# A change to a kernel

A Trainium2 kernel in Tile for eight cores. Each change is traced through the code before it is run; then its result is given, and at the end why.

## The inputs

From the reference program:

~~~python
kernel_name = 'mk_perceiver_d1_seqx_r4_83832b'
~~~

The reference program's inputs, by name, type and shape, before any split over the cores:

~~~text
x: bfloat16 [1, 256, 256]
ctx_1024: bfloat16 [1, 4096, 256]
L0_xattn_Wq: bfloat16 [256, 256]
L0_xattn_bq: bfloat16 [256]
L0_xattn_Wk: bfloat16 [256, 256]
L0_xattn_bk: bfloat16 [256]
L0_xattn_Wv: bfloat16 [256, 256]
L0_xattn_bv: bfloat16 [256]
L0_attn_w_qkv: bfloat16 [256, 768]
L0_attn_ln_w: bfloat16 [256]
L0_attn_w_proj: bfloat16 [256, 256]
L0_ffn_ln_g: bfloat16 [256]
L0_ffn_ln_b: bfloat16 [256]
L0_ffn_attn_w: bfloat16 [256, 256]
L0_ffn_attn_b: bfloat16 [256]
L0_ffn_gate_w: bfloat16 [256, 8]
L0_ffn_w1: bfloat16 [8, 256, 1024]
L0_ffn_b1: bfloat16 [8, 1024]
L0_ffn_w2: bfloat16 [8, 1024, 256]
L0_ffn_b2: bfloat16 [8, 256]
L0_ffn_next_w: bfloat16 [256, 256]
L0_ffn_next_b: bfloat16 [256]
~~~

## The kernel

This version passes the check below. Lines that stand in the diff are not repeated here, as marked.

~~~python
import numpy as np
import ml_dtypes
import concourse.bass as bass
from concourse import mybir
BF = mybir.dt.bfloat16
F32 = mybir.dt.float32
ACT = mybir.ActivationFunctionType
# ... lines 8 to 54 stand in the diff
    tab_np, msk_np, off = _tables()
    tab_d = nc.inline_tensor(tab_np, name="ktab")
    msk_d = nc.inline_tensor(msk_np, name="kmsk")
    GROUPS = [list(range(8))]
    with tc.sbuf_pool(name="sb", bufs=1) as sb, tc.psum_pool(name="ps", bufs=8) as ps:
        def T(shape, dt, name):
# ... lines 61 to 158 stand in the diff
            for dc in range(2):
                nc.tensor.matmul(pb[:, cc : cc + 1], wT[:, 1, dc, cc * 128 : cc * 128 + 128], colsb[:, dc : dc + 1], start=dc == 0, stop=dc == 1)
        nc.vector.tensor_scalar(bm[:], pb[:], 1.0 / 16, None, ALU.mult)
# ... lines 162 to 184 stand in the diff
            for ac in range(2):
# ... lines 186 to 350 stand in the diff
        pc = PS([1, 256])
        for a in range(2):
# ... lines 353 to 410 stand in the diff
~~~

## The check

Each version is built for the chip and then run in the instruction-level simulator with its race detector on. The run must end, and the outputs must be finite and agree with the reference within bounds. A version can fail by a data race, a semaphore race, a deadlock, NaN or inf, wrong values, a read of memory that it has not written, or a refusal by the build. The simulator fills memory that was never written with NaN and refuses most reads of bytes that still belong to an earlier tile. Tile gives a tile its slot at its first write; tiles of one tag take their slots in the order in which the code first writes them, while other ready work may be reordered; a deadlock over slots is found when the kernel is built.

## Change 1, to the kernel above

~~~diff
--- before.py
+++ after.py
@@ -8,47 +8,41 @@
 ALU = mybir.AluOpType
 AX = mybir.AxisListType
 def input_shard_spec():
+    eight = ("core_a", "core_b", "hbm")
     return {
-        "ctx_1024": (None, ("core_a", "core_b", "hbm"), None),
-        "L0_ffn_w1": (("core_b", "hbm"), None, None),
-        "L0_ffn_b1": (("core_b", "hbm"), None),
-        "L0_ffn_w2": (("core_b", "hbm"), None, None),
-        "L0_ffn_b2": (("core_b", "hbm"), None),
+        "ctx_1024": (None, eight, None),
+        "L0_ffn_w1": (eight, None, None),
+        "L0_ffn_b1": (eight, None),
+        "L0_ffn_w2": (eight, None, None),
+        "L0_ffn_b2": (eight, None),
     }
 def _tables():
     p = np.arange(128)
     parts = {}
-    parts["ident"] = np.eye(128)
-    comb = np.zeros((128, 98))
-    comb[p, 33 + 2 * (p % 16)] = 1.0
-    parts["comb"] = comb
+    parts["comb"] = np.concatenate(
+        [p[:, None] % 16 == np.arange(32)[None, :], p[:, None] % 16 + 16 == np.arange(32)[None, :]], axis=1
+    ) * 1.0
     parts["hmask"] = (p[:, None] // 16 == np.arange(8)[None, :]) * 0.25
-    parts["bmask"] = (p[:, None] // 32 == np.arange(64)[None, :] // 16) * 1.0
-    parts["perm"] = (p[:, None] == (p[None, :] ^ 16)) * 1.0
-    parts["seli"] = (p[:, None] % 32 == np.arange(32)[None, :]) * 1.0
+    parts["bmask"] = (p[:, None] // 16 == p[None, :] // 16) * 1.0
+    parts["seli"] = (p[:, None] % 16 == np.arange(16)[None, :]) * 1.0
+    parts["nmask"] = (p[:, None] // 16 % 2 == np.arange(2)[None, :]) * 1.0
     b1s = np.zeros((128, 256))
-    for k in range(16):
-        b1s[k, k * 16 : k * 16 + 16] = 1.0
+    for k in range(8):
+        b1s[k, k * 32 : k * 32 + 32] = 1.0
     parts["b1s"] = b1s
-    b2s = np.zeros((128, 32))
-    for k in range(2):
-        b2s[k, k * 16 : k * 16 + 16] = 1.0
-    parts["b2s"] = b2s
     off, cols, o = {}, [], 0
     for k, v in parts.items():
         off[k] = (o, o + v.shape[1])
         cols.append(v)
         o += v.shape[1]
     tab = np.concatenate(cols, axis=1)
-    if tab.shape[1] % 2:
-        tab = np.pad(tab, ((0, 0), (0, 1)))
-    msk = np.zeros((2, 128, 64))
-    i = p % 32
-    l = np.arange(32)
-    for par in range(2):
-        msk[par, :, :32] = np.where(l[None, :] <= i[:, None], 0.0, -1e30)
-        msk[par, :, 32:] = 0.0 if par == 1 else -1e30
-    return tab.astype(ml_dtypes.bfloat16), msk.astype(ml_dtypes.bfloat16), off
+    msk = np.zeros((4, 128, 4, 2, 16))
+    i = p % 16
+    for q in range(4):
+        for r4 in range(4):
+            ok = 16 * r4 + np.arange(16)[None, :] <= 16 * q + i[:, None]
+            msk[q, :, r4, :, :] = np.where(ok, 0.0, -1e30)[:, None, :]
+    return tab.astype(ml_dtypes.bfloat16), msk.reshape(4, 128, 128).astype(ml_dtypes.bfloat16), off
 def kernel(tc, ins, outs):
     nc = tc.nc
     out = outs[0]
@@ -61,98 +55,113 @@
             return sb.tile(shape, dt, name=name)
         def PS(shape, dt=F32, name="pt"):
             return ps.tile(shape, dt, name=name, tag="ps")
+        def wload(eng, t, name):
+            eng.dma_start(out=t, in_=ins[name].rearrange("(k p) c -> p k c", p=128))
+        nc.scalar.preload_act_table_set("natural_log_exp_and_others")
+        wqk = T([128, 2, 2, 256], BF, "wqk")
         x_sb = T([128, 2, 256], BF, "x_sb")
-        nc.sync.dma_start(out=x_sb[:], in_=ins["x"].rearrange("o (p n) c -> (o p) n c", n=2))
-        tab = T([128, tab_np.shape[1]], BF, "tab")
-        wqk = T([128, 2, 2, 256], BF, "wqk")
-        nc.scalar.dma_start(out=wqk[:, 0], in_=ins["L0_xattn_Wq"].rearrange("(k p) c -> p k c", p=128))
-        nc.scalar.dma_start(out=wqk[:, 1], in_=ins["L0_xattn_Wk"].rearrange("(k p) c -> p k c", p=128))
-        nc.sync.dma_start(out=tab[:], in_=tab_d[:, :])
+        xf = ins["x"].rearrange("o s c -> (o s) c")
+        nc.sync.dma_start(out=x_sb[:], in_=xf.rearrange("(n p) c -> p n c", n=2))
+        wload(nc.scalar, wqk[:, 0], "L0_xattn_Wq")
+        wload(nc.sync, wqk[:, 1], "L0_xattn_Wk")
         ctx = T([128, 4, 256], BF, "ctx")
-        nc.sync.dma_start(out=ctx[:], in_=ins["ctx_1024"].rearrange("o (p n) c -> (o p) n c", n=4))
-        wv = T([128, 2, 256], BF, "wv")
-        nc.sync.dma_start(out=wv[:], in_=ins["L0_xattn_Wv"].rearrange("(k p) c -> p k c", p=128))
+        nc.scalar.dma_start(out=ctx[:], in_=ins["ctx_1024"].rearrange("o (p n) c -> (o p) n c", n=4))
+        warm = T([128, 512], BF, "warm")
+        nc.vector.memset(warm[:], 0.0)
+        ones = T([128, 128], BF, "ones")
+        nc.vector.memset(ones[:], 1.0)
+        eps5 = T([128, 1], F32, "eps5")
+        nc.vector.memset(eps5[:], 1e-5)
+        eps6 = T([128, 1], F32, "eps6")
+        nc.vector.memset(eps6[:], 1e-6)
+        eps10 = T([128, 1], F32, "eps10")
+        nc.vector.memset(eps10[:], 1e-10)
+        v = T([128, 4, 257], BF, "v")
+        nc.vector.memset(v[:, :, 256:257], 1.0)
+        identt = T([128, 128], BF, "identt")
+        nc.gpsimd.affine_select(out=identt[:], in_=ones[:], pattern=[[-1, 128]], compare_op=ALU.is_equal, fill=0.0, base=0, channel_multiplier=1)
+        ident = identt[:]
         rows = T([8, 128], BF, "rows")
         for k, nm in enumerate(["L0_xattn_bq", "L0_attn_ln_w", "L0_ffn_ln_g", "L0_ffn_ln_b"]):
             nc.gpsimd.dma_start(out=rows[2 * k : 2 * k + 2, :], in_=ins[nm].rearrange("(a p) -> a p", p=128))
+        wv = T([128, 2, 256], BF, "wv")
+        wload(nc.sync, wv[:], "L0_xattn_Wv")
+        tab = T([128, tab_np.shape[1]], BF, "tab")
+        nc.sync.dma_start(out=tab[:], in_=tab_d[:, :])
         wqkv = T([128, 2, 768], BF, "wqkv")
-        nc.sync.dma_start(out=wqkv[:], in_=ins["L0_attn_w_qkv"].rearrange("(k p) c -> p k c", p=128))
+        wload(nc.sync, wqkv[:], "L0_attn_w_qkv")
+        bvb = T([32, 256], BF, "bvb")
+        nc.gpsimd.dma_start(out=bvb[:], in_=ins["L0_xattn_bv"][:].partition_broadcast(32))
+        pid = nc.sync.partition_id()
+        xg = T([32, 256], BF, "xg")
+        for n in range(2):
+            nc.sync.dma_start(out=xg[16 * n : 16 * n + 16, :], in_=xf[bass.ds(pid * 16 + 128 * n, 16), :])
+        mask = T([128, 128], BF, "mask")
+        nc.sync.dma_start(out=mask[:], in_=msk_d[bass.ds(pid % 4, 1), :, :].rearrange("o p c -> (o p) c"))
         aw = T([128, 2, 256], BF, "aw")
-        nc.sync.dma_start(out=aw[:], in_=ins["L0_ffn_attn_w"].rearrange("(k p) c -> p k c", p=128))
-        bvb = T([64, 256], BF, "bvb")
-        nc.gpsimd.dma_start(out=bvb[:], in_=ins["L0_xattn_bv"][:].partition_broadcast(64))
-        pid = nc.sync.partition_id()
-        xg = T([64, 256], BF, "xg")
-        xf = ins["x"].rearrange("o s c -> (o s) c")
-        nc.sync.dma_start(out=xg[0:32, :], in_=xf[bass.ds(pid * 32, 32), :])
-        sib = pid // 2 * 64 + (1 - pid % 2) * 32
-        nc.sync.dma_start(out=xg[32:64, :], in_=xf[bass.ds(sib, 32), :])
-        mask = T([128, 64], BF, "mask")
-        nc.sync.dma_start(out=mask[:], in_=msk_d[bass.ds(pid % 2, 1), :, :].rearrange("o p c -> (o p) c"))
+        wload(nc.sync, aw[:], "L0_ffn_attn_w")
         wp = T([128, 2, 256], BF, "wp")
-        nc.sync.dma_start(out=wp[:], in_=ins["L0_attn_w_proj"].rearrange("(k p) c -> p k c", p=128))
+        wload(nc.sync, wp[:], "L0_attn_w_proj")
         abr = T([1, 256], BF, "abr")
-        nc.sync.dma_start(out=abr[:], in_=ins["L0_ffn_attn_b"].rearrange("(o c) -> o c", o=1))
-        b1r = T([16, 128], BF, "b1r")
-        nc.sync.dma_start(out=b1r[:], in_=ins["L0_ffn_b1"].rearrange("e (f p) -> (e f) p", p=128))
-        b2r = T([2, 256], BF, "b2r")
-        nc.sync.dma_start(out=b2r[:], in_=ins["L0_ffn_b2"][:, :])
+        nc.gpsimd.dma_start(out=abr[:], in_=ins["L0_ffn_attn_b"].rearrange("(o c) -> o c", o=1))
+        b1r = T([8, 128], BF, "b1r")
+        nc.gpsimd.dma_start(out=b1r[:], in_=ins["L0_ffn_b1"].rearrange("e (f p) -> (e f) p", p=128))
+        b2r = T([1, 256], BF, "b2r")
+        nc.gpsimd.dma_start(out=b2r[:], in_=ins["L0_ffn_b2"][:, :])
         nbr = T([1, 256], BF, "nbr")
-        nc.sync.dma_start(out=nbr[:], in_=ins["L0_ffn_next_b"].rearrange("(o c) -> o c", o=1))
-        w1 = T([128, 2, 2, 1024], BF, "w1")
-        w2 = T([128, 2, 8, 256], BF, "w2")
-        for e in range(2):
-            nc.sync.dma_start(out=w1[:, e], in_=ins["L0_ffn_w1"][e].rearrange("(k p) c -> p k c", p=128))
-        for e in range(2):
-            nc.sync.dma_start(out=w2[:, e], in_=ins["L0_ffn_w2"][e].rearrange("(k p) c -> p k c", p=128))
+        nc.gpsimd.dma_start(out=nbr[:], in_=ins["L0_ffn_next_b"].rearrange("(o c) -> o c", o=1))
+        w1 = T([128, 2, 1024], BF, "w1")
+        nc.sync.dma_start(out=w1[:], in_=ins["L0_ffn_w1"].rearrange("e (k p) c -> p (e k) c", p=128))
+        w2 = T([128, 8, 256], BF, "w2")
         nw = T([128, 2, 256], BF, "nw")
-        nc.sync.dma_start(out=nw[:], in_=ins["L0_ffn_next_w"].rearrange("(k p) c -> p k c", p=128))
         def c_(name, rows_=128):
             a, b = off[name]
             return tab[:rows_, a:b]
-        ident = c_("ident")
-        eps5 = T([128, 1], F32, "eps5")
-        nc.gpsimd.memset(eps5[:], 1e-5)
-        eps6 = T([128, 1], F32, "eps6")
-        nc.gpsimd.memset(eps6[:], 1e-6)
-        eps10 = T([128, 1], F32, "eps10")
-        nc.gpsimd.memset(eps10[:], 1e-10)
-        ones = T([128, 128], BF, "ones")
-        nc.gpsimd.memset(ones[:], 1.0)
-        vbd = T([128, 4, 64], BF, "vbd")
-        nc.gpsimd.memset(vbd[:], 0.0)
+        pw = PS([128, 512])
+        for _ in range(5):
+            nc.tensor.matmul(pw[:], warm[:, 0:128], warm[:], start=True, stop=True)
         def rsqrt(dst, src, eps_t, scale=1.0, n=128):
             nc.scalar.activation(dst, src, ACT.Ln, bias=eps_t[:n, :], scale=scale)
             nc.scalar.activation(dst, dst, ACT.Exp, scale=-0.5)
-        xn = T([128, 2, 256], BF, "xn")
+        xc = T([128, 2, 256], BF, "xc")
         st = T([128, 2, 6], F32, "st")
         mv = T([128, 2, 2], F32, "mv")
-        rs = T([128, 2, 1], F32, "rs")
+        rs = T([128, 2], F32, "rs")
+        dg = T([128, 2, 128], BF, "dg")
         for n in range(2):
             nc.vector.bn_stats(st[:, n], x_sb[:, n])
+        for n in range(2):
             nc.vector.bn_aggr(mv[:, n], st[:, n])
-        rsqrt(rs[:, :, 0], mv[:, :, 1], eps5)
-        for n in range(2):
-            nc.vector.tensor_scalar(xn[:, n], x_sb[:, n], mv[:, n, 0:1], rs[:, n], ALU.subtract, ALU.mult)
+        rsqrt(rs[:], mv[:, :, 1], eps5)
+        for n in range(2):
+            nc.vector.tensor_scalar(xc[:, n], x_sb[:, n], mv[:, n, 0:1], None, ALU.subtract)
+        for n in range(2):
+            nc.vector.tensor_scalar(dg[:, n], ident, rs[:, n : n + 1], None, ALU.mult)
         wT = T([128, 2, 2, 256], BF, "wT")
         for w in range(2):
             pt = PS([128, 2, 256], BF)
             for dc in range(2):
                 for ac in range(2):
                     nc.tensor.transpose(pt[:, dc, ac * 128 : ac * 128 + 128], wqk[:, w, ac, dc * 128 : dc * 128 + 128], ident)
-            (nc.scalar.copy if w == 0 else nc.vector.tensor_copy)(wT[:, w], pt[:])
-        cols = T([128, 8], F32, "cols")
-        colsb = T([128, 8], BF, "colsb")
-        pt = PS([128, 8], BF)
-        nc.tensor.transpose(pt[:], rows[:], ident[:8, :8])
-        nc.vector.tensor_copy(colsb[:], pt[:])
-        nc.vector.tensor_copy(cols[:], pt[:])
+            nc.scalar.copy(wT[:, w], pt[:])
         m_sb = T([128, 2, 256], BF, "m_sb")
         pm = PS([128, 2, 256])
         for ac in range(2):
             for dc in range(2):
                 nc.tensor.matmul(pm[:, ac], wT[:, 0, dc, ac * 128 : ac * 128 + 128], wT[:, 1, dc], start=dc == 0, stop=dc == 1)
         nc.scalar.mul(m_sb[:], pm[:], 1.0 / 16)
+        xT = T([128, 2, 2, 128], BF, "xT")
+        pt = PS([128, 2, 2, 128])
+        for n in range(2):
+            for ac in range(2):
+                nc.tensor.matmul(pt[:, ac, n], xc[:, n, ac * 128 : ac * 128 + 128], dg[:, n], start=True, stop=True)
+        nc.vector.tensor_copy(xT[:], pt[:])
+        cols = T([128, 8], F32, "cols")
+        colsb = T([128, 8], BF, "colsb")
+        ptc = PS([128, 8], BF)
+        nc.tensor.transpose(ptc[:], rows[:], ident[:8, :8])
+        nc.vector.tensor_copy(colsb[:], ptc[:])
+        nc.vector.tensor_copy(cols[:], ptc[:])
         bm = T([128, 2], F32, "bm")
         pb = PS([128, 2])
         for cc in range(2):
@@ -162,23 +171,9 @@
         ctxT = T([128, 2, 4, 128], BF, "ctxT")
         for cc in range(2):
             pt = PS([128, 4, 128], BF)
-            for n in range(4):
-                nc.tensor.transpose(pt[:, n], ctx[:, n, cc * 128 : cc * 128 + 128], ident)
+            for k in range(4):
+                nc.tensor.transpose(pt[:, k], ctx[:, k, cc * 128 : cc * 128 + 128], ident)
             (nc.scalar.copy if cc == 0 else nc.vector.tensor_copy)(ctxT[:, cc], pt[:])
-        v = T([128, 4, 256], BF, "v")
-        for h in range(2):
-            pv = PS([128, 2, 256])
-            for k in range(2):
-                n = 2 * h + k
-                for cc in range(2):
-                    nc.tensor.matmul(pv[:, k], ctxT[:, cc, n], wv[:, cc], start=cc == 0, stop=cc == 1)
-            nc.scalar.copy(v[:, 2 * h : 2 * h + 2], pv[:])
-        xT = T([128, 2, 2, 128], BF, "xT")
-        pt = PS([128, 2, 2, 128], BF)
-        for n in range(2):
-            for ac in range(2):
-                nc.tensor.transpose(pt[:, ac, n], xn[:, n, ac * 128 : ac * 128 + 128], ident)
-        nc.vector.tensor_copy(xT[:], pt[:])
         qk = T([128, 2, 2, 128], BF, "qk")
         pq = PS([128, 2, 256])
         for cc in range(2):
@@ -186,165 +181,186 @@
                 nc.tensor.matmul(pq[:, cc], m_sb[:, ac, cc * 128 : cc * 128 + 128], xT[:, ac], start=ac == 0, stop=ac == 1)
         nc.vector.tensor_scalar(qk[:, 0], pq[:, 0], bm[:, 0:1], None, ALU.add)
         nc.scalar.activation(qk[:, 1], pq[:, 1], ACT.Identity, bias=bm[:, 1:2])
-        nmax = T([128, 2], F32, "nmax")
-        lsum = T([128, 2], F32, "lsum")
-        pexp = T([128, 2, 512], BF, "pexp")
-        pT = T([128, 2, 4, 128], BF, "pT")
+        nmb = T([128, 2], BF, "nmb")
+        sts = []
         for n in range(2):
             s = PS([128, 512])
             for cc in range(2):
                 nc.tensor.matmul(s[:], qk[:, cc, n], ctxT[:, cc], start=cc == 0, stop=cc == 1)
-            nc.vector.tensor_reduce(nmax[:, n : n + 1], s[:], AX.X, ALU.max, negate=True)
-            nc.scalar.activation(pexp[:, n], s[:], ACT.Exp, bias=nmax[:, n : n + 1], accum_out=lsum[:, n : n + 1])
-        nmall = T([128, 8, 2], F32, "nmall")
+            nc.vector.tensor_reduce(nmb[:, n : n + 1], s[:], AX.X, ALU.max, negate=True)
+        for n in range(2):
+            sT = PS([128, 4, 128])
+            sts.append(sT)
+            for k in range(4):
+                for cc in range(2):
+                    nc.tensor.matmul(sT[:, k], ctxT[:, cc, k], qk[:, cc, n], start=k == 0 and cc == 0, stop=False, skip_group_check=True)
+        for h in range(2):
+            pv = PS([128, 2, 256])
+            for k in range(2):
+                for cc in range(2):
+                    nc.tensor.matmul(pv[:, k], ctxT[:, cc, 2 * h + k], wv[:, cc], start=cc == 0, stop=cc == 1)
+            nc.scalar.copy(v[:, 2 * h : 2 * h + 2, 0:256], pv[:])
+        pT = T([128, 2, 4, 128], BF, "pT")
+        for n in range(2):
+            nc.tensor.matmul(sts[n][:], nmb[:, n : n + 1].to_broadcast([128, 128]), ident.unsqueeze(1).to_broadcast([128, 4, 128]), start=False, stop=True, skip_group_check=True)
+            nc.scalar.activation(pT[:, n], sts[n][:], ACT.Exp)
+        nmall = T([128, 8, 2], BF, "nmall")
         with tc.collective(replica_groups=GROUPS, shared_outs=[nmall[:]], sems=1) as cc_:
             (recv,) = cc_.sems
-            inc = cc_.remote_dma_broadcast_einops(nmall[:], nmax[:], remote_sem=recv, repeat="R p f -> S p R f")
+            inc = cc_.remote_dma_broadcast_einops(nmall[:], nmb[:], remote_sem=recv, repeat="R p f -> S p R f")
             cc_.wait_inc(recv, inc, acquire=[nmall[:]])
         ngm = T([128, 2], F32, "ngm")
         nc.vector.tensor_reduce(ngm[:], nmall[:].rearrange("p r n -> p n r"), AX.X, ALU.min)
-        wdf = T([128, 2], F32, "wdf")
-        nc.vector.tensor_sub(wdf[:], ngm[:], nmax[:])
-        stat = T([128, 4], BF, "stat")
-        nc.scalar.activation(stat[:, 0:2], wdf[:], ACT.Exp)
-        wgt = T([128, 4], F32, "wgt")
-        nc.vector.tensor_copy(wgt[:, 0:2], stat[:, 0:2])
-        nc.vector.tensor_mul(stat[:, 2:4], lsum[:], wgt[:, 0:2])
-        psw = PS([128, 4])
-        nc.tensor.matmul(psw[:], c_("perm"), stat[:], start=True, stop=True)
-        pTs = T([128, 2, 4, 128], BF, "pTs")
-        for n in range(2):
-            pt = PS([128, 4, 128], BF)
+        wgt = T([128, 2], F32, "wgt")
+        nc.vector.tensor_sub(wgt[:], ngm[:], nmb[:])
+        nc.scalar.activation(wgt[:], wgt[:], ACT.Exp)
+        obuf = T([128, 2, 258], BF, "obuf")
+        nc.gpsimd.memset(obuf[:, :, 257:258], 0.0)
+        for n in range(2):
+            po = PS([128, 257])
             for k in range(4):
-                nc.tensor.transpose(pt[:, k], pexp[:, n, k * 128 : k * 128 + 128], ident)
-            (nc.scalar.copy if n == 0 else nc.vector.tensor_copy)(pT[:, n], pt[:])
-            sw = pt[:].rearrange("p k (a s r) -> p (k a) s r", s=2, r=16)[:, :, ::-1]
-            (nc.scalar.copy if n == 0 else nc.vector.tensor_copy)(pTs[:, n].rearrange("p k (a s r) -> p (k a) s r", s=2, r=16), sw)
-        obuf = T([128, 4, 258], BF, "obuf")
-        nc.gpsimd.memset(obuf[:, :, 257:258], 0.0)
-        nc.vector.tensor_copy(obuf[:, 0:2, 256], stat[:, 2:4])
-        nc.vector.tensor_copy(wgt[:, 2:4], psw[:, 0:2])
-        nc.vector.tensor_copy(obuf[:, 2:4, 256], psw[:, 2:4])
-        for ab in range(2):
-            po = PS([128, 2, 256])
-            for n in range(2):
-                for k in range(4):
-                    lhs = (pT, pTs)[ab][:, n, k]
-                    nc.tensor.matmul(po[:, n], lhs, v[:, k], start=k == 0, stop=k == 3)
-            j = 2 * ab
-            nc.vector.tensor_scalar(obuf[:, j, 0:256], po[:, 0], wgt[:, j : j + 1], None, ALU.mult)
-            nc.scalar.mul(obuf[:, j + 1, 0:256], po[:, 1], wgt[:, j + 1 : j + 2])
-        rbuf = T([128, 4, 258], BF, "rbuf")
+                nc.tensor.matmul(po[:], pT[:, n, k], v[:, k], start=k == 0, stop=k == 3)
+            if n == 0:
+                nc.vector.tensor_scalar(obuf[:, n, 0:257], po[:], wgt[:, n : n + 1], None, ALU.mult)
+            else:
+                nc.scalar.mul(obuf[:, n, 0:257], po[:], wgt[:, n : n + 1])
+        rbuf = T([128, 2, 258], BF, "rbuf")
         with tc.collective(replica_groups=GROUPS, shared_outs=[rbuf[:]], sems=1) as cc_:
             (recv,) = cc_.sems
             inc = cc_.remote_dma_broadcast_einops(rbuf[:], obuf[:], remote_sem=recv, rearrange="R (S r) b f -> S (R r) b f")
             cc_.wait_inc(recv, inc, acquire=[rbuf[:]])
-        px = PS([64, 257])
+        nc.gpsimd.tensor_copy(w2[0:1, 0, 0:1], rbuf[0:1, 0, 0:1])
+        nc.sync.dma_start(out=w2[:], in_=ins["L0_ffn_w2"].rearrange("e (k p) c -> p (e k) c", p=128))
+        wload(nc.sync, nw[:], "L0_ffn_next_w")
+        px = PS([32, 257])
         ca, _ = off["comb"]
-        for j in range(4):
-            o = 33 - (j // 2 * 32 + j % 2)
-            nc.tensor.matmul(px[:], tab[:, ca + o : ca + o + 64], rbuf[:, j, 0:257], start=j == 0, stop=j == 3)
+        for n in range(2):
+            nc.tensor.matmul(px[:], tab[:, ca + 32 * n : ca + 32 * n + 32], rbuf[:, n, 0:257], start=n == 0, stop=n == 1)
         nc.gpsimd.tensor_add(xg[:], xg[:], bvb[:])
-        rl = T([64, 1], F32, "rl")
+        rl = T([32, 1], F32, "rl")
         nc.vector.reciprocal(rl[:], px[:, 256:257])
-        x1 = T([64, 256], F32, "x1")
+        x1 = T([32, 256], F32, "x1")
         nc.vector.scalar_tensor_tensor(x1[:], px[:, 0:256], rl[:], xg[:], ALU.mult, ALU.add)
-        def stats(src, n, name):
-            s6 = T([n, 6], F32, name + "s6")
-            m2 = T([n, 2], F32, name + "m2")
+        def stats(src, name):
+            s6 = T([32, 6], F32, name + "s6")
+            m2 = T([32, 2], F32, name + "m2")
             nc.vector.bn_stats(s6[:], src)
             nc.vector.bn_aggr(m2[:], s6[:])
             return m2
-        m2 = stats(x1[:], 64, "a")
-        r1 = T([64, 1], F32, "r1")
-        rsqrt(r1[:], m2[:, 1:2], eps5, n=64)
-        x1n = T([64, 256], BF, "x1n")
-        nc.vector.tensor_scalar(x1n[:], x1[:], m2[:, 0:1], r1[:], ALU.subtract, ALU.mult)
+        m2 = stats(x1[:], "a")
+        r1 = T([32, 1], F32, "r1")
+        rsqrt(r1[:], m2[:, 1:2], eps5, n=32)
+        x1c = T([32, 256], BF, "x1c")
+        nc.vector.tensor_scalar(x1c[:], x1[:], m2[:, 0:1], None, ALU.subtract)
+        d1 = T([32, 32], BF, "d1")
+        nc.vector.tensor_scalar(d1[:], ident[:32, :32], r1[:], None, ALU.mult)
         x1b = T([32, 256], BF, "x1b")
-        nc.gpsimd.tensor_copy(x1b[:], x1[0:32, :])
-        pt = PS([128, 2, 64], BF)
+        nc.gpsimd.tensor_copy(x1b[:], x1[:])
+        pt = PS([128, 2, 32])
         for ac in range(2):
-            nc.tensor.transpose(pt[:, ac], x1n[:, ac * 128 : ac * 128 + 128], ident[:64, :64])
-        x1T = T([128, 2, 2, 64], BF, "x1T")
-        nc.vector.tensor_copy(x1T[:, :, 0], pt[:])
-        nc.scalar.copy(x1T[:, :, 1], pt[:])
-        pqk = PS([128, 2, 96])
+            nc.tensor.matmul(pt[:, ac], x1c[:, ac * 128 : ac * 128 + 128], d1[:], start=True, stop=True)
+        x1T = T([128, 2, 32], BF, "x1T")
+        nc.vector.tensor_copy(x1T[:], pt[:])
+        x1Ta = T([128, 2, 8, 32], BF, "x1Ta")
+        with tc.collective(replica_groups=GROUPS, shared_outs=[x1Ta[:]], sems=1) as cc_:
+            (recv,) = cc_.sems
+            inc = cc_.remote_dma_broadcast_einops(x1Ta[:], x1T[:], remote_sem=recv, repeat="R p a t -> S p a R t")
+            cc_.wait_inc(recv, inc, acquire=[x1Ta[:]])
+        pqk = PS([128, 2, 64])
+        for w in (1, 0):
+            for dc in range(2):
+                for ac in range(2):
+                    nc.tensor.matmul(pqk[:, dc, w * 32 : w * 32 + 32], wqkv[:, ac, w * 256 + dc * 128 : w * 256 + dc * 128 + 128], x1T[:, ac], start=ac == 0, stop=ac == 1)
+        sq = T([128, 2, 64], BF, "sq")
+        nc.scalar.activation(sq[:], pqk[:], ACT.Square)
+        pss = PS([128, 64])
+        for dc in range(2):
+            nc.tensor.matmul(pss[:], ones[:], sq[:, dc], start=dc == 0, stop=dc == 1)
+        lss = T([128, 64], F32, "lss")
+        rqk = T([128, 64], BF, "rqk")
+        nc.scalar.activation(lss[:], pss[:], ACT.Ln, bias=eps6[:], scale=1.0 / 256)
+        nc.scalar.activation(rqk[:], lss[:], ACT.Exp, scale=-0.5)
+        krk = T([128, 8, 32], BF, "krk")
+        with tc.collective(replica_groups=GROUPS, shared_outs=[krk[:]], sems=1) as cc_:
+            (recv,) = cc_.sems
+            inc = cc_.remote_dma_broadcast_einops(krk[:], rqk[:, 32:64], remote_sem=recv, repeat="R p t -> S p R t")
+            cc_.wait_inc(recv, inc, acquire=[krk[:]])
+        lw2 = T([128, 2], F32, "lw2")
+        nc.gpsimd.tensor_mul(lw2[:], cols[:, 2:4], cols[:, 2:4])
+        hm = T([128, 2, 8], BF, "hm")
+        for dc in range(2):
+            nc.gpsimd.tensor_scalar(hm[:, dc], c_("hmask"), lw2[:, dc : dc + 1], None, ALU.mult)
+        qn = T([128, 2, 32], BF, "qn")
+        nc.vector.tensor_mul(qn[:], pqk[:, :, 0:32], rqk[:, 0:32].unsqueeze(1).to_broadcast([128, 2, 32]))
+        qbd = T([128, 2, 2, 8, 16], BF, "qbd")
+        for hc in range(2):
+            nc.vector.tensor_mul(
+                qbd[:, hc],
+                qn[:, hc].rearrange("p (n i) -> p n i", n=2).unsqueeze(2).to_broadcast([128, 2, 8, 16]),
+                hm[:, hc].unsqueeze(1).unsqueeze(3).to_broadcast([128, 2, 8, 16]),
+            )
+        nmk = T([128, 2], F32, "nmk")
+        nc.gpsimd.tensor_copy(nmk[:], c_("nmask"))
+        hpe = nc.tensor.partition_id() // 4
+        hdv = nc.vector.partition_id() // 4
+        x1Tf = x1Ta[:].rearrange("p a r t -> p a (r t)")
+        pk = PS([128, 2, 128])
         for dc in range(2):
             for ac in range(2):
-                nc.tensor.matmul(pqk[:, dc, 32:96], wqkv[:, ac, 256 + dc * 128 : 384 + dc * 128], x1T[:, ac, 0], start=ac == 0, stop=ac == 1)
-        for dc in range(2):
-            for ac in range(2):
-                nc.tensor.matmul(pqk[:, dc, 0:32], wqkv[:, ac, dc * 128 : 128 + dc * 128], x1T[:, ac, 0, 0:32], start=ac == 0, stop=ac == 1)
+                nc.tensor.matmul(pk[:, dc], wqkv[:, ac, 256 + dc * 128 : 384 + dc * 128], x1Tf[:, ac, bass.ds(hpe * 128, 128)], start=ac == 0, stop=ac == 1)
         pv = PS([128, 256])
         for ac in range(2):
-            nc.tensor.matmul(pv[:], x1T[:, ac].rearrange("p a b -> p (a b)"), wqkv[:, ac, 512:768], start=ac == 0, stop=ac == 1)
-        sq = T([128, 2, 96], BF, "sq")
-        nc.scalar.activation(sq[:], pqk[:], ACT.Square)
-        kT = T([128, 2, 64], BF, "kT")
-        nc.vector.tensor_copy(kT[:], pqk[:, :, 32:96])
-        lw2 = T([128, 2], F32, "lw2")
-        nc.gpsimd.tensor_mul(lw2[:], cols[:, 2:4], cols[:, 2:4])
-        hm = T([128, 2, 8], F32, "hm")
-        for dc in range(2):
-            nc.gpsimd.tensor_scalar(hm[:, dc], c_("hmask"), lw2[:, dc : dc + 1], None, ALU.mult)
-        qbd = T([128, 2, 8, 32], BF, "qbd")
-        for dc in range(2):
-            nc.vector.tensor_mul(
-                qbd[:, dc],
-                pqk[:, dc, 0:32].unsqueeze(1).to_broadcast([128, 8, 32]),
-                hm[:, dc].unsqueeze(2).to_broadcast([128, 8, 32]),
-            )
-        prk = PS([128, 64])
-        for dc in range(2):
-            nc.tensor.matmul(prk[:], ones[:], sq[:, dc, 32:96], start=dc == 0, stop=dc == 1)
-        rk = T([128, 64], F32, "rk")
-        rsqrt(rk[:], prk[:], eps6, scale=1.0 / 256)
-        sqr = T([128, 2, 4, 32], BF, "sqr")
-        nc.gpsimd.tensor_copy(sqr[:], sq[:, :, 0:32].unsqueeze(2).to_broadcast([128, 2, 4, 32]))
-        prq = PS([128, 1])
-        for dc in range(2):
-            nc.tensor.matmul(prq[:], sqr[:, dc].rearrange("p a b -> p (a b)"), ones[:, 0:1], start=dc == 0, stop=dc == 1)
-        rq = T([128, 1], F32, "rq")
-        rsqrt(rq[:], prq[:], eps6, scale=1.0 / 256)
-        s2 = PS([128, 4, 64])
-        nc.tensor.matmul(s2[:], ident, mask[:].unsqueeze(1).to_broadcast([128, 4, 64]), start=True, stop=False, skip_group_check=True)
-        for b in range(4):
-            nc.tensor.matmul(s2[:, b], qbd[:, b // 2, (b % 2) * 4 : (b % 2) * 4 + 4].rearrange("p a b -> p (a b)"), kT[:, b // 2], start=False, stop=True, skip_group_check=True)
-        t2 = T([128, 4, 64], F32, "t2")
-        nc.vector.tensor_mul(t2[:], s2[:], rk[:].unsqueeze(1).to_broadcast([128, 4, 64]))
-        tm = T([128, 4], F32, "tm")
-        nc.vector.tensor_reduce(tm[:], t2[:], AX.X, ALU.max)
-        nc.vector.tensor_sub(t2[:], t2[:], tm[:].unsqueeze(2).to_broadcast([128, 4, 64]))
-        p2 = T([128, 4, 64], BF, "p2")
-        nc.scalar.activation(p2[:], t2[:], ACT.Exp, scale=rq[:])
-        l2 = T([128, 4], F32, "l2")
-        nc.vector.tensor_reduce(l2[:], p2[:], AX.X, ALU.add)
+            nc.tensor.matmul(pv[:], x1Tf[:, ac, bass.ds(hpe * 128, 128)], wqkv[:, ac, 512:768], start=ac == 0, stop=ac == 1)
+        kT = T([128, 2, 128], BF, "kT")
+        krkf = krk[:].rearrange("p r t -> p (r t)")
+        for dc in range(2):
+            nc.vector.tensor_mul(kT[:, dc], pk[:, dc], krkf[:, bass.ds(hdv * 128, 128)])
+        vbd = T([128, 2, 2, 128], BF, "vbd")
+        for n in range(2):
+            nc.scalar.mul(vbd[:, :, n], pv[:].rearrange("p (a b) -> p a b", a=2), nmk[:, n : n + 1])
+        s2 = []
+        for hc in range(2):
+            s = PS([128, 4, 2, 16])
+            s2.append(s)
+            nc.tensor.matmul(s[:], ident, mask[:].rearrange("p (a b c) -> p a b c", a=4, b=2), start=True, stop=False, skip_group_check=True)
+        for hc in range(2):
+            for n in range(2):
+                nc.tensor.matmul(s2[hc][:, :, n], qbd[:, hc, n].rearrange("p a b -> p (a b)"), kT[:, hc].rearrange("p (a b c) -> p a b c", a=4, b=2)[:, :, n], start=False, stop=True, skip_group_check=True)
+        tm = T([128, 2, 2], F32, "tm")
+        t2 = T([128, 2, 4, 2, 16], F32, "t2")
+        p2 = T([128, 2, 4, 2, 16], BF, "p2")
+        l2 = T([128, 2, 2], F32, "l2")
+        for hc in range(2):
+            nc.vector.tensor_reduce(tm[:, hc], s2[hc][:].rearrange("p a n r -> p n a r"), AX.XY, ALU.max)
+        for hc in range(2):
+            nc.vector.tensor_sub(t2[:, hc], s2[hc][:], tm[:, hc].unsqueeze(1).unsqueeze(3).to_broadcast([128, 4, 2, 16]))
+            nc.scalar.activation(p2[:, hc], t2[:, hc], ACT.Exp)
+        p2T = T([128, 2, 128], BF, "p2T")
+        ym = T([128, 2, 2, 128], BF, "ym")
+        pos = []
+        for hc in range(2):
+            pt = PS([128, 128], BF)
+            nc.tensor.transpose(pt[:], p2[:, hc].rearrange("p a n r -> p (a n r)"), ident)
+            nc.scalar.copy(p2T[:, hc], pt[:])
+        for hc in range(2):
+            nc.vector.tensor_reduce(l2[:, hc], p2[:, hc].rearrange("p a n r -> p n a r"), AX.XY, ALU.add)
         nc.vector.reciprocal(l2[:], l2[:])
-        bmr = T([128, 4, 64], F32, "bmr")
-        nc.vector.tensor_mul(bmr[:], c_("bmask").unsqueeze(1).to_broadcast([128, 4, 64]), l2[:].unsqueeze(2).to_broadcast([128, 4, 64]))
-        pvv = pv[:].rearrange("p (a b c) -> p a b c", a=2, b=2)
-        vbv = vbd[:].rearrange("p (a b) c -> p a b c", b=2)
-        nc.scalar.copy(vbv[0:64, :, 0], pvv[0:64, :, 0])
-        nc.scalar.copy(vbv[64:128, :, 1], pvv[64:128, :, 1])
-        pt = PS([128, 2, 128], BF)
-        for a in range(2):
-            nc.tensor.transpose(pt[:, a], p2[:, 2 * a : 2 * a + 2].rearrange("p a b -> p (a b)"), ident)
-        p2T = T([128, 2, 128], BF, "p2T")
-        nc.scalar.copy(p2T[:], pt[:])
-        po = PS([128, 4, 64])
-        for a in range(2):
-            nc.tensor.matmul(po[:, 2 * a : 2 * a + 2], p2T[:, a], vbd[:, 2 * a : 2 * a + 2], start=True, stop=True)
-        ym = T([128, 4, 64], BF, "ym")
-        nc.vector.tensor_mul(ym[:], po[:], bmr[:])
-        py = PS([128, 2, 32])
-        for a in range(2):
-            nc.tensor.matmul(py[:, a], ym[:, 2 * a : 2 * a + 2].rearrange("p a b -> p (a b)"), c_("seli"), start=True, stop=True)
+        selr = T([128, 2, 2, 16], BF, "selr")
+        nc.vector.tensor_mul(selr[:], c_("seli").unsqueeze(1).unsqueeze(1).to_broadcast([128, 2, 2, 16]), l2[:].unsqueeze(3).to_broadcast([128, 2, 2, 16]))
+        for hc in range(2):
+            po = PS([128, 2, 128])
+            nc.tensor.matmul(po[:], p2T[:, hc], vbd[:, hc], start=True, stop=True)
+            nc.vector.tensor_mul(ym[:, hc], po[:], c_("bmask").unsqueeze(1).to_broadcast([128, 2, 128]))
+        py = PS([128, 2, 2, 16])
+        for hc in range(2):
+            for n in range(2):
+                nc.tensor.matmul(py[:, hc, n], ym[:, hc, n], selr[:, hc, n], start=True, stop=True)
         yT = T([128, 2, 32], BF, "yT")
-        nc.vector.tensor_copy(yT[:], py[:])
+        nc.vector.tensor_copy(yT[:], py[:].rearrange("p a n i -> p a (n i)"))
         px2 = PS([32, 256])
-        nc.tensor.matmul(px2[:], ident[:32, :32], x1b[:], start=True, stop=False)
-        for a in range(2):
-            nc.tensor.matmul(px2[:], yT[:, a], wp[:, a], start=False, stop=a == 1)
+        nc.tensor.matmul(px2[:], ident[:32, :32], x1b[:], start=True, stop=False, skip_group_check=True)
+        for a in range(2):
+            nc.tensor.matmul(px2[:], yT[:, a], wp[:, a], start=False, stop=True, skip_group_check=True)
         gw = T([128, 2, 256], BF, "gw")
         for a in range(2):
             nc.gpsimd.tensor_scalar(gw[:, a], aw[:, a], cols[:, 4 + a : 5 + a], None, ALU.mult)
@@ -353,58 +369,64 @@
             nc.tensor.matmul(pc[:], colsb[:, 6 + a : 7 + a], aw[:, a], start=a == 0, stop=a == 1)
         cvec = T([1, 256], BF, "cvec")
         nc.vector.tensor_add(cvec[:], pc[:], abr[:])
-        x2 = T([32, 256], F32, "x2")
-        nc.scalar.copy(x2[:], px2[:])
-        m3 = stats(px2[:], 32, "b")
+        m3 = stats(px2[:], "b")
         rz = T([32, 2], F32, "rz")
-        rsqrt(rz[:, 0:1], m3[:, 1:2], eps5, n=32)
-        rsqrt(rz[:, 1:2], m3[:, 1:2], eps10, scale=1.0 + 1e-5, n=32)
-        xc = T([32, 256], BF, "xc")
-        nc.vector.tensor_scalar(xc[:], px2[:], m3[:, 0:1], None, ALU.subtract)
+        nc.scalar.activation(rz[:, 0:1], m3[:, 1:2], ACT.Ln, bias=eps5[:32, :])
+        nc.scalar.activation(rz[:, 1:2], m3[:, 1:2], ACT.Ln, bias=eps10[:32, :], scale=1.0 + 1e-5)
+        nc.scalar.activation(rz[:], rz[:], ACT.Exp, scale=-0.5)
+        nc.scalar.preload_act_table(ACT.Gelu)
+        x2c = T([32, 256], BF, "x2c")
+        nc.vector.tensor_scalar(x2c[:], px2[:], m3[:, 0:1], None, ALU.subtract)
         dz = T([32, 2, 32], BF, "dz")
-        for a in range(2):
-            nc.vector.tensor_scalar(dz[:, a], ident[:32, :32], rz[:, a : a + 1], None, ALU.mult)
+        nc.vector.tensor_mul(dz[:], ident[:32, :32].unsqueeze(1).to_broadcast([32, 2, 32]), rz[:].unsqueeze(2).to_broadcast([32, 2, 32]))
         pz = PS([128, 2, 64])
         for a in range(2):
-            nc.tensor.matmul(pz[:, a], xc[:, a * 128 : a * 128 + 128], dz[:].rearrange("p a b -> p (a b)"), start=True, stop=True)
+            nc.tensor.matmul(pz[:, a], x2c[:, a * 128 : a * 128 + 128], dz[:].rearrange("p a b -> p (a b)"), start=True, stop=True)
         zT = T([128, 2, 64], BF, "zT")
         nc.vector.tensor_copy(zT[:], pz[:])
         pxa = PS([128, 2, 32])
         for dc in range(2):
-            nc.tensor.matmul(pxa[:, dc], cvec[0:1, dc * 128 : dc * 128 + 128], ones[0:1, 0:32], start=True, stop=False)
-            nc.tensor.matmul(pxa[:, dc], ident, zT[:, dc, 0:32], start=False, stop=False)
+            nc.tensor.matmul(pxa[:, dc], cvec[0:1, dc * 128 : dc * 128 + 128], ones[0:1, 0:32], start=dc == 0, stop=False, skip_group_check=True)
+        ph = PS([128, 8, 32])
+        nc.tensor.matmul(ph[:].rearrange("p f t -> p (f t)"), b1r[:], c_("b1s", 8), start=True, stop=False, skip_group_check=True)
+        pyT = PS([128, 2, 32])
+        for a in range(2):
+            nc.tensor.matmul(pyT[:, a], b2r[0:1, a * 128 : a * 128 + 128], ones[0:1, 0:32], start=a == 0, stop=False, skip_group_check=True)
+        pf = PS([128, 2, 32])
+        for a in range(2):
+            nc.tensor.matmul(pf[:, a], nbr[0:1, a * 128 : a * 128 + 128], ones[0:1, 0:32], start=a == 0, stop=False, skip_group_check=True)
+        for dc in range(2):
+            nc.tensor.matmul(pxa[:, dc], ident, zT[:, dc, 0:32], start=False, stop=False, skip_group_check=True)
             for a in range(2):
-                nc.tensor.matmul(pxa[:, dc], gw[:, a, dc * 128 : dc * 128 + 128], zT[:, a, 32:64], start=False, stop=a == 1)
+                nc.tensor.matmul(pxa[:, dc], gw[:, a, dc * 128 : dc * 128 + 128], zT[:, a, 32:64], start=False, stop=a == 1, skip_group_check=True)
         xa = T([128, 2, 32], BF, "xa")
         nc.vector.tensor_copy(xa[:], pxa[:])
-        hT = T([128, 2, 8, 16], BF, "hT")
-        ph = PS([128, 2, 8, 16])
-        nc.tensor.matmul(ph[:].rearrange("p e f t -> p (e f t)"), b1r[:], c_("b1s", 16), start=True, stop=False, skip_group_check=True)
-        for e in range(2):
-            for f in range(8):
+        hT = T([128, 8, 32], BF, "hT")
+        for g in range(2):
+            for f in range(4 * g, 4 * g + 4):
                 for a in range(2):
-                    nc.tensor.matmul(ph[:, e, f], w1[:, e, a, f * 128 : f * 128 + 128], xa[:, a, e * 16 : e * 16 + 16], start=False, stop=a == 1, skip_group_check=True)
-            nc.scalar.activation(hT[:, e], ph[:, e], ACT.Gelu)
-        pyT = PS([128, 2, 32])
-        for a in range(2):
-            nc.tensor.matmul(pyT[:, a], b2r[:, a * 128 : a * 128 + 128], c_("b2s", 2), start=a == 0, stop=False, skip_group_check=True)
-        for e in range(2):
+                    nc.tensor.matmul(ph[:, f], w1[:, a, f * 128 : f * 128 + 128], xa[:, a], start=False, stop=a == 1, skip_group_check=True)
+            nc.scalar.activation(hT[:, 4 * g : 4 * g + 4], ph[:, 4 * g : 4 * g + 4], ACT.Gelu)
+        for f in range(8):
             for a in range(2):
-                for f in range(8):
-                    nc.tensor.matmul(pyT[:, a, e * 16 : e * 16 + 16], w2[:, e, f, a * 128 : a * 128 + 128], hT[:, e, f], start=False, stop=f == 7, skip_group_check=True)
+                nc.tensor.matmul(pyT[:, a], w2[:, f, a * 128 : a * 128 + 128], hT[:, f], start=False, stop=f == 7, skip_group_check=True)
         yfT = T([128, 2, 32], BF, "yfT")
         nc.vector.tensor_copy(yfT[:], pyT[:])
-        pf = PS([32, 256])
-        nc.tensor.matmul(pf[:], ones[0:1, 0:32], nbr[:], start=True, stop=False)
-        for a in range(2):
-            nc.tensor.matmul(pf[:], yfT[:, a], nw[:, a], start=False, stop=a == 1)
-        gf = T([32, 256], F32, "gf")
-        nc.scalar.activation(gf[:], pf[:], ACT.Gelu)
+        for oc in range(2):
+            for a in range(2):
+                nc.tensor.matmul(pf[:, oc], nw[:, a, oc * 128 : oc * 128 + 128], yfT[:, a], start=False, stop=a == 1, skip_group_check=True)
+        gT = T([128, 2, 32], BF, "gT")
+        nc.scalar.activation(gT[:], pf[:], ACT.Gelu)
+        for a in range(2):
+            nc.tensor.matmul(px2[:, a * 128 : a * 128 + 128], gT[:, a], ident, start=False, stop=True, skip_group_check=True)
         res = T([32, 256], BF, "res")
-        nc.vector.tensor_add(res[:], gf[:], x2[:])
+        nc.vector.tensor_copy(res[:, 0:128], px2[:, 0:128])
+        nc.scalar.copy(res[:, 128:256], px2[:, 128:256])
         every = T([32, 8, 256], BF, "every")
         with tc.collective(replica_groups=GROUPS, shared_outs=[every[:]], sems=1) as cc_:
             (recv,) = cc_.sems
             inc = cc_.remote_dma_broadcast_einops(every[:], res[:], remote_sem=recv, repeat="R p f -> S p R f")
             cc_.wait_inc(recv, inc, acquire=[every[:]])
-        nc.sync.dma_start(out=out.rearrange("o (r p) f -> (o p) r f", p=32), in_=every[:])
+        ov = out.rearrange("o (n s r) f -> (o n) r s f", n=2, s=8)
+        for n in range(2):
+            (nc.sync, nc.scalar)[n].dma_start(out=ov[n], in_=every[16 * n : 16 * n + 16])
~~~

### Trace

1. Hunks in order.
 - Shard spec: FFN tensors go from four shards to eight. Tables are rebuilt: `comb`, `bmask`, `seli`, `nmask`, `b1s`, and `msk` becomes (4,128,128).
 - Loads: x is remapped, `identt` is built on GpSimd, `v` gets 257 columns, `w1`/`w2` hold one expert, PE warm-up is added.
 - Front end: `xc` and `dg` replace `xn`; the xT transpose becomes a matmul.
 - Cross attention: scores are computed transposed in `sts`; `nmb` is bf16; `obuf` and `rbuf` shrink to two planes.
 - Self attention: new exchanges `x1Ta` and `krk`, dynamic slices on PE and DVE.
 - Tail: `px2` stays open to the end; biases are preloaded into `ph`, `pyT`, `pf`; the output goes out in two DMAs.

2. Token map. x is read as `"(n p) c -> p n c"`, so row p, plane n is token 128n+p. The send `"R (S r) b f -> S (R r) b f"` with eight cores gives r=16. Core S receives partition 16R+r, which is its tokens 128n+16S+r. `comb` plane 0 sends p to column p%16 and plane 1 to p%16+16, so px row 16n+r sums over R. `xg[16n..]` reads `pid * 16 + 128 * n`, 16 rows: for pid 7, n=1 that is 240..255. Rows match and stay in range.

3. Does each token still meet its expert? Before, core pid held tokens 32·pid+16e with expert 2·(pid%4)+e, which is the 16-token block index mod 8. Now block 8n+pid mod 8 equals pid. With `eight` in the order core_a, core_b, hbm, and the old pair giving pid%4, shard pid is on core pid. `w1` as `"e (k p) c -> p (e k) c"` with e=1 is [128,2,1024]; `w2` is [128,8,256]. Consistent.

4. Identity and table. `affine_select` has value p−j, keeps 1.0 where it equals 0 and fills 0 elsewhere, from `ones` that VectorE set. The table width is 64+8+128+16+2+256=474, and every slice goes through `off`. No `c_("ident")`, `perm` or `b2s` reader is left in the printed lines.

5. Front end values. `pt[:, ac, n]` = xc.T @ diag(rs), in a tile of 2·2·128·4 = 2048 bytes, one bank. Each 128-column region is a complete group, so the later `start=True` clears only bits of finished data. The rounding of `rs` to bf16 is about 0.4 % at most per token. `pm` reads `wT`, written by ScalarE beforehand.

6. Transposed scores. `start=k == 0 and cc == 0` clears the bank once; k=0,cc=1 adds. For k=1,cc=0 the bits are clear and it overwrites, then cc=1 adds; k=3 goes the same way. The Trainium skill's page on PSUM states exactly this idiom, first_mm on the bank's first matmul only. The closing matmul has lhsT nmb[q] broadcast over 128 columns and rhs the identity repeated four times: out[m,k,q'] = nmb[q'], 512 columns. All bits are set by then, so it adds −max. Exp gives `pT` [ctx, query], the lhsT for `po`.

7. Is the max consistent after rounding to bf16? The same `nmb` is used for exp, for the send, and for `wgt = ngm − nmb`, so the rounding cancels between cores. Column 256 of `v` is 1.0, so po[:,256] is the sum, scaled with the rest. `obuf` column 257 is memset, so nothing unwritten is sent. The reduction into bf16 is a max, no accumulation.

8. The `w2` pacing: GpSimd copies one element of `rbuf` into `w2`, then the full DMA overwrites it. Tile orders this write after write on the same tile, and `w2` readers come after the DMA.

9. Self attention keys. Windows of 64 tokens: core S has window 2n+S//4, position 16(S%4)+r. `hpe = pid // 4` is 0 or 1, so `ds(hpe*128,128)` covers four cores of 32 columns, ends at 128 or 256, in the order (r4,n,i). The mask q=pid%4 allows 16·r4+j <= 16q+i. For q=0, r4=0 is triangular and r4=1..3 masked; for q=3 the first three are open. No row is fully masked.

10. RMS factors. `pqk[:, dc, 32:64]` holds K (w=1). `pss` from the all-ones lhsT carries each token's sum on all partitions; `rqk[:, 32:64]` is broadcast as `krk[p,R,t]`, and `krkf` uses the same `ds`. `pk` is K of those tokens, from the same bf16 x1T. `qn` takes columns 0:32. The head norm weight is squared once in `hm`, with 0.25.

11. Logits and output. `s2[hc]` first takes the mask over all 128 columns with start, then n=0 and n=1 add at [:, :, n], 4 runs of 16. Rows are (h,i). The reductions over "p n a r" axes XY give [128,2]. `p2T` rows are (a,n,r), so p//16%2 is n, which is `nmask`; `vbd[:, hc, n]` zeroes the other plane's keys. `ym` keeps p//16 == c//16, and `selr` folds i with 1/l2[hc,n]. py[c,hc,n,i] lands in yT column 16n+i, the row order of `x1b`.

12. Operand rules. `tensor_mul` and `scalar_tensor_tensor` have one PSUM tensor each; the PE outputs start at partition 0; GpSimd touches SBUF only. SBUF pairs start at partition 0, so no quadrant hold arises. Bf16 PSUM writes are PE transposes of even, unit-step length. The new calls `preload_act_table_set` and `preload_act_table` are builder methods whose bodies are not printed; the named set is one the Trainium skill's ScalarE page lists.

13. Long accumulation in `px2`. Its first matmul starts, two add, VectorE reads it, and much later `gT[:, a]` @ ident adds into columns 128a. Could another start clear its bits? Live tiles have separate banks, and none of its own later matmuls starts. The residual survives in fp32. The final reads by VectorE and ScalarE share the bank; Tile serialises two engines on one tensor's bank.

14. Slots, eight banks in one tag. Around `sts`: two held, plus two pv and then po. Around self attention: pk, pv, s2 twice, and pt. Tail: px2, pc, pz, pxa, ph, pyT, pf is seven. None of their releases waits for a tile first written later than the eighth, so no slot cycle appears. `pw` is never read, so its release follows its matmuls.

15. Bias preloads. `pxa`, `pyT`, `pf` start at index 0 only; index 1 finds clear bits and overwrites. `ph` starts over all 256 columns with b1r[8,128] and `b1s` blocks of 32. All later ones add.

16. Exchanges. The data sent for `krk` does not depend on receiving `x1Ta`, and every core issues them in one program order, each with its own semaphore and destination. `every[16n+r,S]` goes to `ov[n]` at [r,s], token 128n+16s+r, matching step 2; the two DMAs write disjoint DRAM.

17. Weighing. No fault was followed to a failure. The riskiest new access is the pid-dependent slice of `x1Ta` on PE and of `krk` on DVE; `hpe = nc.tensor.partition_id() // 4` bounds the first, `hdv = nc.vector.partition_id() // 4` the second, and the collectives' `acquire` orders them. The remaining doubt is the builder's view of the register slices and preload calls. A pass is expected.

Verdict before the run: it passes the check (chance of passing: 85 in 100).

### Result

The version passed the check.

## Why change 1 passed

A near version read memory that it had not written, or went out of bounds:

~~~text
concourse.bass_interp.WorkerFailure: Worker process crashed during simulation: 2 (exit code 1), 3 (exit code 1), 5 (exit code 1), 6 (exit code 1), 7 (exit code 1), 8 (exit code 1)
Worker 2 raised ValueError: xg_137: access pattern [[4096, 2], [1, 4096]] at element offset 0, with 2-byte elements, spans bytes [0, 8192) of each partition, counted from the tensor's first byte there, but the tensor's bytes there are [0, 512). On trn2 a run past the end does not wrap into the next partition: it lands on whatever is allocated after the tensor in the same one. Keep the access inside the tensor, or allocate one tensor that covers the whole range
[cut]
~~~

From that version to this one:

~~~diff
--- before.py
+++ after.py
@@ -95,5 +95,6 @@
         pid = nc.sync.partition_id()
         xg = T([32, 256], BF, "xg")
-        nc.sync.dma_start(out=xg[:].rearrange("(n r) c -> n r c", n=2), in_=xf.rearrange("(n p) c -> n p c", n=2)[:, bass.ds(pid * 16, 16), :])
+        for n in range(2):
+            nc.sync.dma_start(out=xg[16 * n : 16 * n + 16, :], in_=xf[bass.ds(pid * 16 + 128 * n, 16), :])
         mask = T([128, 128], BF, "mask")
         nc.sync.dma_start(out=mask[:], in_=msk_d[bass.ds(pid % 4, 1), :, :].rearrange("o p c -> (o p) c"))
~~~

The place where this version could most easily have broken is the load of `xg`, whose 32 rows are two groups of 16 tokens, 128 apart in x. `for n in range(2):` with `out=xg[16 * n : 16 * n + 16, :]` keeps it right: dim 0 of each destination steps one row over 16 partitions, and 256 bf16 elements fill exactly 512 bytes per partition. The source `xf[bass.ds(pid * 16 + 128 * n, 16), :]` ends at row 255 for pid 7, n=1.

The near version moved both groups in one DMA through `xg[:].rearrange("(n r) c -> n r c", n=2)`. Dim 0 then steps 16 rows, 16 × 256 = 4096 elements, with count 2, and the 16 rows merge into `[1, 4096]`. That is the message's pattern `[[4096, 2], [1, 4096]]`: 8192 bytes inside one partition where the tensor has 512.

The deciding rule is in the message and in the Trainium skill's page on DMA: an SBUF operand takes its partition from dim 0 only, and later steps run along that partition. The reshape on the DRAM source is not what the message names. No chip run of either version is shown here.

The pid-dependent slices of `x1Ta` and `krk` start at 0 or 128 and stay inside 256 columns.

The trace in hindsight. The forecast was right. Step 17 decided it, on the row, mask and bit checks of steps 2, 6, 9 and 13. Step 2 closed the `xg` load by token range alone, "Rows match and stay in range", true as far as it goes; the partition form of the destination, where the near version failed, was never tested.

Step 12 is false in "`tensor_mul` and `scalar_tensor_tensor` have one PSUM tensor each": the `tensor_mul` calls for `lw2`, `qbd`, `selr` and `dz` have none; at most one holds.

The result settles step 17's open doubt about the register slices and the preload calls, for the build and the simulator only. Step 3's "shard pid is on core pid" rested on a guess about the shard order, which the agreeing values support.

To carry over. When one DMA into SBUF is to fill several partition groups, check that only the destination's dim 0 steps partitions; a reshape such as `"(n r) c -> n r c"` puts partitions in a later dim and runs past the row, so use one DMA per group or do the blocking on the DRAM side.
